# A change to a kernel

A Trainium2 kernel in raw Bass. Each change is traced through the code before it is run; then its result is given, and at the end why.

## The inputs

From the reference program:

~~~python
kernel_name = 'mk_early_fusion_d1_tok_img768_r4_19c204'
~~~

The reference program's inputs, by name, type and shape:

~~~text
x: float32 [16, 3, 96, 96]
txt: float32 [16, 77, 192]
L0_tok_proj_w: float32 [192, 768]
L0_tok_proj_b: float32 [192]
L0_attn_w_qkv: float32 [192, 576]
L0_attn_b_qkv: float32 [576]
L0_attn_scale: float32 [12]
L0_attn_w_proj: float32 [192, 192]
L0_attn_b_proj: float32 [192]
L0_ffn_posembed: float32 [16, 192]
L0_ffn_pos_w: float32 [192, 192]
L0_ffn_pos_b: float32 [192]
L0_ffn_gate_w: float32 [192, 192]
L0_ffn_gate_b: float32 [192]
L0_ffn_eg_w: float32 [16, 96, 192]
L0_ffn_eu_w: float32 [16, 96, 192]
L0_ffn_ed_w: float32 [16, 192, 192]
L0_ffn_sg_w: float32 [192, 384]
L0_ffn_su_w: float32 [192, 384]
L0_ffn_sd_w: float32 [384, 192]
L0_ffn_ln_g: float32 [192]
L0_ffn_ln_b: float32 [192]
L0_ffn_m1_w: float32 [192, 192]
L0_ffn_m1_b: float32 [192]
L0_ffn_m2_w: float32 [192, 192]
L0_ffn_m2_b: float32 [192]
~~~

## The kernel

This version passes the check below. Parts that the changes do not touch are left out, as marked.

~~~python
from contextlib import ExitStack
import concourse.bass as bass
from concourse import mybir
F32 = mybir.dt.float32
BF16 = mybir.dt.bfloat16
U16 = mybir.dt.uint16
U8 = mybir.dt.uint8
ALU = mybir.AluOpType
ACT = mybir.ActivationFunctionType
AX_X = mybir.AxisListType.X
IMAGES, CHANNELS, SIDE, PATCH = 16, 3, 96, 16
PATCHES = (SIDE // PATCH) ** 2
TEXT = 77
TOK = PATCHES + TEXT
TOKENS = IMAGES * TOK
PDIM = CHANNELS * PATCH * PATCH
PCH = PDIM // 128
D = 192
HALF = D // 2
HEADS, DH = 12, 16
HG = HEADS // 4
EXPERTS = 16
TOP = D // 2
ROUNDS = TOP // 8
SHARED = 2 * D
GRP = 4
BPT = EXPERTS // GRP
COLS = GRP * TOP
TILE = 128
OCT = 16
PER = TILE // OCT
LO, HI = 16, D // 16
STEP = 120
# ... lines 34 to 36 left out
LOW_P = 32
# ... lines 38 to 40 left out
EPS1, EPS2 = 1e-5, 1e-6
def build(nc, patches, txt, w_patch, b_patch, w_qk, scale, w_v, w_o, pos_t, w_pos, w_gate, b_gate, w_shared,
          w_sdown, w_exp, w_down, w_m1, w_m2, cols, ident_in, place_in, code_in, mask_in, out):
    tok_d = nc.dram_tensor("tok_d", [TOKENS, D], F32, kind="Internal").ap()
    norm_d = nc.dram_tensor("norm_d", [TOKENS, D], F32, kind="Internal").ap()
    normt_d = nc.dram_tensor("normt_d", [HALF, 2, TOKENS], F32, kind="Internal").ap()
    digit_d = nc.dram_tensor("digit_d", [2, 2, 2, TILE, COLS], BF16, kind="Internal").ap()
    with ExitStack() as ctx:
        def sb(name, shape, dt=F32):
            return ctx.enter_context(nc.sbuf_tensor(name, shape, dt))
        def sem(name):
            return ctx.enter_context(nc.semaphore(name))
        ident = sb("ident", [128, 128])
        wgate = sb("wgate", [HALF + 1, 2, EXPERTS, D])
        wshared = sb("wshared", [HALF, 2, 4, D])
        wsdown = sb("wsdown", [HALF, 4, D])
        wexp = sb("wexp", [TOP, EXPERTS, 2 * D])
        wdown = sb("wdown", [HALF, EXPERTS, 2, D])
        wm1 = sb("wm1", [HALF, 2, D])
        wm2 = sb("wm2", [HALF + 1, 2, D])
        colv = sb("colv", [HALF, 8])
        place = sb("place", [128, 16 + 128])
# ... lines 63 to 80 stand in the diff
        def sem(name):
# ... lines 82 to 91 stand in the diff
        pe_row = sb("pe_row", [EXPERTS, D])
        pe_col = sb("pe_col", [HALF, 2, EXPERTS])
        pstat = sb("pstat", [EXPERTS, 4])
        mask = sb("mask", [TOK, 4, TOK])
# ... lines 96 to 112 stand in the diff
        bst = sb("bst", [TOK, 6])
        mv = sb("mv", [TOK, 2])
        bst2 = sb("bst2", [TOK, 6])
        mv2 = sb("mv2", [TOK, 2])
        ve = sb("ve", [TOK, 2])
        rstd = sb("rstd", [TOK, 2])
        nmax = sb("nmax", [TOK, HEADS])
        rsum = sb("rsum", [TOK, HEADS])
        rinv = sb("rinv", [TOK, HEADS])
        early_in = sem("early_in")
        zeroed = sem("zeroed")
# ... lines 124 to 216 stand in the diff
                                 accum_out=pstat[:, 1:2]).then_inc(setup_act, 1)
# ... lines 218 to 253 stand in the diff
                wqk[:, :, 0:HG, :].rearrange("p k c (h d) -> p k (c h) d", h=4),
                wqk[:, :, 0:HG, :].rearrange("p k c (h d) -> p k (c h) d", h=4),
                bass.AP(tensor=scl[:].tensor, offset=scl[:].offset,
                        ap=[list(scl[:].ap[0]), [0, 2], [1, HEADS], [0, 32]]), ALU.mult).then_inc(setup_vec, 1)
            dve.wait_ge(setup_pe, 1)
            nc.vector.tensor_reduce(pstat[:, 0:1], ps[0:EXPERTS, 0, 0:D], AX_X, ALU.max, negate=True).then_inc(setup_vec, 1)
            dve.wait_ge(setup_act, 3)
# ... lines 261 to 309 stand in the diff
            for k in range(2):
# ... lines 311 to 317 stand in the diff
                                           ident[0:EXPERTS, 0:EXPERTS])
# ... lines 319 to 385 stand in the diff
PREPARE = 9
MISC_B, LOOK_B, XG_B, GU_B, Y_B, CODE_B = 0, 1, 3, 4, 5, 6
def units_of(m):
    first = [(0, None, 0), (1, None, 1)] if m == 0 else []
    return first + [(2 + GRP * m + j, GRP * m + j, None) for j in range(GRP)]
def unit_spots(m):
    n = len(units_of(m))
    return [3 + 3 * j for j in range(n)] if n == 4 else [2 + 2 * j for j in range(n)]
def gate_spots():
    return {3: (0, 0), 6: (0, 1), 11: (1, 0), 14: (1, 1)}
def experts(nc, sb, sem, tok_d, norm_d, normt_d, digit_d, out, ident, wgate, wshared, wsdown, wexp, wdown,
            wm1, wm2, colv, place, powers, codef, ps):
# ... lines 398 to 402 left out
    rows = sb("rows", [128, 2, OCT, COLS], BF16)
# ... lines 404 to 446 left out
    scaled, weighted, x_turned, xwt_ready = sem("scaled"), sem("weighted"), sem("x_turned"), sem("xwt_ready")
# ... lines 448 to 458 left out
    def steady(eng):
        eng.sem_inc(passed, 1)
    def slots(eng, slot):
        slot(0, 0, False)
        slot(0, 1, True)
        slot(0, 2, True)
        with eng.Fori(0, TILES - 2) as t:
            slot(t, 3, True)
            for g in range(3):
                slot(t + 1, g, True)
        slot(TILES - 2, 3, True)
        for g in range(BPT):
            slot(TILES - 1, g, True)
# ... lines 472 to 479 left out
    with nc.Block() as block:
        @block.sync
        def _(sp):
            def load_gate(t):
                sp.dma_start(nt_gate[0:HALF, :, :], normt_d[:, :, bass.ds(t * STEP, TILE)]).then_inc(nt_gate_in, 16)
                for j in range(PER):
                    src = norm_d[bass.ds(t * STEP + j * OCT, OCT), :].rearrange("o (hi lo) -> hi o lo", lo=LO)
                    sp.dma_start(hr[HI * j:HI * (j + 1), :, :], src).then_inc(hr_in, 16)
            def load_mlp(t):
                sp.dma_start(nt_mlp[:], normt_d[:, :, bass.ds(t * STEP, TILE)]).then_inc(nt_mlp_in, 16)
# ... lines 490 to 503 left out
            def slot(t, g, mlp):
                n, par = t * BPT + g, g % 2
                if g == 1 and not last_tile(t):
                    sp.wait_ge(gated, 2 * BPT * t + 2 * BPT)
                    steady(sp)
                    sp.wait_ge(split, t + 1)
                    steady(sp)
                    load_gate(t + 1)
                sp.wait_ge(coded, n + 1)
                steady(sp)
                sp.dma_start(digit_d[par].rearrange("a k p c -> p a k c"), dcode[:, par]).then_inc(digits_out, 16)
                sp.wait_ge(digits_out, 16 * n + 16)
                steady(sp)
                if not isinstance(n, int) or n >= 2:
                    sp.wait_ge(code_done, OCT * n - OCT)
                    steady(sp)
                for a in range(2):
                    sp.dma_start(rows[LOW_P * a:LOW_P * a + 2 * PER, par, :, :],
                                 digit_d[par, a].rearrange("k (t o) c -> (k t) o c", o=OCT)).then_inc(rows_in, 16)
                if g == 0 and mlp:
                    build_table(t, 1)
                if g == 2 and not last_tile(t):
                    sp.wait_ge(gate_up, UNITS * t + 2)
                    steady(sp)
                    load_mlp(t + 1)
                if g == 3:
                    sp.wait_ge(fin_ready, t)
                    steady(sp)
                    sp.dma_start(resid[:], tok_d[bass.ds(t * STEP, TILE), :]).then_inc(resid_in, 16)
                    if not last_tile(t):
                        build_table(t + 1, 0)
# ... lines 535 to 537 left out
        def _(dve):
            nc.vector.memset(nt_gate[HALF:HALF + 1, :, :], 1.0).then_inc(b_ones, 1)
            nc.vector.memset(st1[HALF:HALF + 1, :, :], 2.0).then_inc(b_ones, 1)
            nc.vector.memset(rows[:], 1.0).then_inc(b_ones, 1)
            nc.vector.memset(table[:], 0.0).then_inc(b_ones, 1)
            def slot(t, g, mlp):
                n, par = t * BPT + g, g % 2
                for pair in range(2):
                    dve.wait_ge(keys_ready, 2 * n + pair + 1)
# ... lines 547 to 551 left out
                    for r in range(ROUNDS):
                        at = slice(8 * r, 8 * r + 8)
                        for x, e in enumerate(two):
                            if r:
                                dve.wait_ge(chain, done - 1 + x)
                            nc.vector.max(vals[:, par, e, at], keys[:, g, e, :]).then_inc(chain, 1)
                        done += 2
                        for x, e in enumerate(two):
                            dve.wait_ge(chain, done - 1 + x)
# ... lines 561 to 706 left out
        def _(pool):
# ... lines 708 to 738 left out
            def slot(t, g, mlp):
                n, par = t * BPT + g, g % 2
                m = (g - 1) % BPT
                tm = t if g else t - 1
                units = units_of(m) if mlp else []
                spots = unit_spots(m)
                pool.wait_ge(weights_ready, n + 1)
                nc.gpsimd.tensor_tensor(einv[:, par, :], esum[:, par, :], powers[:, 4:8], ALU.pow).then_inc(inverted, 1)
                for o in range(OCT):
                    pool.wait_ge(looked_out, OCT * n + o + 1)
                    if mlp or o >= 4:
                        pool.wait_ge(placed, OCT * n + o - 3)
                    nc.gpsimd.tensor_tensor(picked[:, o % 4, :], looked_s[:, o % 4, :], code[:, o % 4, 1, :],
                                            ALU.mult).then_inc(picked_ready, 1)
                    if o == PREPARE and not (last_tile(t) and g == BPT - 1):
                        square(n + 1, 1 - par)
                    for (u, e, half), spot in zip(units, spots):
                        if spot == o:
                            hide(tm, u)
                    if g == 3 and not last_tile(t) and o in (1, 3, 5, 7):
                        split_part(t + 1, o // 2)
                    if g == 2 and mlp and o in FINAL_POOL and not (isinstance(t, int) and t == 0):
                        final(t - 1, FINAL_POOL[o])
                pool.wait_ge(scaled, n + 1)
                if mlp:
                    pool.wait_ge(x_turned, n)
                nc.gpsimd.tensor_tensor(xw[:], xs[:], ew[:, par], ALU.mult).then_inc(weighted, 1)
            def final(t, step):
# ... lines 767 to 778 left out
                if step == 2:
# ... lines 780 to 782 left out
                    nc.gpsimd.tensor_tensor(st1[0:HALF], zt[:], st1[0:HALF], ALU.add).then_inc(st1_ready, 1)
                if step == 3:
# ... lines 785 to 788 left out
                    nc.gpsimd.tensor_tensor(fin[:], m2s[:], resid[:], ALU.add).then_inc(fin_ready, 1)
                    pool.wait_ge(fin_ready, t + 1)
                    rows_out = TILE if last_tile(t) else STEP
                    pool.dma_start(out[bass.ds(t * STEP, rows_out), :], fin[0:rows_out, :]).then_inc(out_done, 16)
# ... lines 793 to 801 left out
        def _(pe):
            def gate(t, g, pair):
# ... lines 804 to 810 left out
                ins.then_inc(gated, 1)
            def make_code(n, par, o, first):
# ... lines 813 to 817 left out
                ins.then_inc(code_done, 1)
# ... lines 819 to 822 left out
            def look(n, o, first):
# ... lines 824 to 829 left out
                ins.then_inc(looked, 1)
# ... lines 831 to 836 left out
            def turn_x(n, t, g):
# ... lines 838 to 843 left out
                ins.then_inc(x_turned, 1)
            def up(tm, u, e, half):
# ... lines 846 to 861 left out
                ins.then_inc(gate_up, 1)
            def down(tm, u, e, half):
# ... lines 864 to 870 left out
                ins.then_inc(downed, 1)
            def final(t, step):
                if step == 0:
# ... lines 874 to 876 left out
                    ins.then_inc(y_turned, 1)
                if step == 1:
                    pe.wait_ge(zt_ready, t + 1)
                    for c in range(2):
                        for k in range(2):
                            ins = nc.tensor.matmul(ps[0:HALF, MISC_B, (2 + c) * TILE:(3 + c) * TILE],
                                                   wm1[:, k, c * HALF:(c + 1) * HALF], zt[:, k, :], start=(k == 0), stop=(k == 1))
                    ins.then_inc(m1_done, 1)
                if step == 2:
                    pe.wait_ge(st1_ready, t + 1)
                    for k in range(2):
                        ins = nc.tensor.matmul(ps[:, MISC_B, 0:D], st1[0:HALF + k, k, :], wm2[0:HALF + k, k, :],
                                               start=(k == 0), stop=(k == 1))
                    ins.then_inc(m2_done, 1)
            def slot(t, g, mlp):
                n, par = t * BPT + g, g % 2
# ... lines 893 to 899 left out
                for o in range(OCT):
# ... lines 901 to 905 left out
                    if o + 2 < OCT:
                        make_code(n, par, o + 2, False)
                    if o >= 3:
                        put(n, o - 3, not mlp)
                    if o in gates:
                        gb, pair = gates[o]
                        if gb == g - 1 and pair == 0 and mlp:
                            pe.wait_ge(xwt_ready, n)
                        gate(t + 1, gb, pair)
# ... lines 915 to 919 left out
                    if g == 2 and o in FINAL_PE and not (isinstance(t, int) and t == 0):
                        final(t - 1, FINAL_PE[o])
                more = not (last_tile(t) and g == BPT - 1)
                if more:
                    first_codes(n + 1, 1 - par, 0)
                put(n, OCT - 3, False)
                put(n, OCT - 2, False)
                if more:
                    first_codes(n + 1, 1 - par, 1)
# ... lines 929 to 935 left out
            for g in range(BPT):
                for pair in range(2):
                    gate(0, g, pair)
            first_codes(0, 0, 0)
            first_codes(0, 0, 1)
            slots(pe, slot)
            tm = TILES - 1
            turn_x(TILES * BPT - 1, TILES - 1, 3)
            rest_units = units_of(BPT - 1)
            for j, (u, e, half) in enumerate(rest_units):
                up(tm, u, e, half)
                if j:
                    down(tm, *rest_units[j - 1])
            down(tm, *rest_units[-1])
            for step in range(3):
                final(tm, step)
def kernel(**inputs):
    import numpy as np
    import concourse.bacc as _bacc
    from concourse import mybir as _mybir
# ... lines 956 to 963 stand in the diff
        return a
    side = SIDE // PATCH
    patches = g["x"].reshape(IMAGES, CHANNELS, side, PATCH, side, PATCH).transpose(0, 1, 3, 5, 2, 4)
    patches = patches.reshape(IMAGES, PCH, 128, PATCHES).transpose(0, 2, 1, 3)
    w_patch = g["L0_tok_proj_w"].T.reshape(PCH, 128, D).transpose(1, 0, 2)
    wqkv, bqkv = g["L0_attn_w_qkv"], g["L0_attn_b_qkv"]
    w_pad = np.zeros((D, 2 * HG, 4, 32), f32)
# ... lines 971 to 977 stand in the diff
        cols[0:HALF, 2 * j:2 * j + 2] = g[name].reshape(2, HALF).T
    cols[:, 8] = -0.5
    cols[:, 12:16] = -1.0
    code = np.zeros((128, 2, 128), f32)
    for a, n in enumerate((HI, LO)):
        for c in range(PER * n):
            at = LOW_P * a + c // n
            code[at, a, c], code[at + PER, a, c], code[LOW_P * a + 2 * PER, a, c] = -1.0, 2.0 * (c % n), 1.0 - (c % n) ** 2
    place = (np.arange(16 + 128)[None, :] == OCT * (p[:, None] // LO) + OCT - 1).astype(f32)
    mask = np.zeros((TOK, 4, TOK), f32)
    mask[np.arange(1, TOK), :, np.arange(1, TOK)] = MASKED
# ... lines 989 to 996 stand in the diff
        w_sdown=g["L0_ffn_sd_w"].reshape(4, HALF, D).transpose(1, 0, 2),
        w_exp=np.concatenate([g["L0_ffn_eg_w"], g["L0_ffn_eu_w"]], axis=2).transpose(1, 0, 2),
        w_down=g["L0_ffn_ed_w"].reshape(EXPERTS, 2, HALF, D).transpose(2, 0, 1, 3),
        w_m1=halves(g["L0_ffn_m1_w"]), w_m2=halves(g["L0_ffn_m2_w"], g["L0_ffn_m2_b"]), cols=cols,
        ident_in=np.eye(128, dtype=f32), place_in=place, code_in=code, mask_in=mask)
    nc = _bacc.Bacc("TRN2", target_bir_lowering=False, num_devices=1)
    args, maps = {}, {}
    for name, a in arrays.items():
        a = np.ascontiguousarray(a)
        maps[f"in_{name}"] = a
        args[name] = nc.dram_tensor(f"in_{name}", a.shape, _mybir.dt.from_np(a.dtype), kind="ExternalInput").ap()
# ... lines 1008 to 1010 left out
    return r.results[0]["out_0"].reshape(IMAGES, TOK, D)
~~~

## The check

Each version is built for the chip and then run in the instruction-level simulator with its race detector on. The run must end, and the outputs must be finite and agree with the reference within bounds. A version can fail by a data race, a semaphore race, a deadlock, NaN or inf, wrong values, a read of memory that it has not written, or a refusal by the build. The simulator fills memory that was never written with NaN and refuses most reads of bytes that still belong to an earlier tile.

## Change 1, to the kernel above

~~~diff
--- before.py
+++ after.py
@@ -63,18 +63,16 @@
         powers = sb("powers", [128, 8])
         codef = sb("codef", [128, 2, 128])
         ps = ctx.enter_context(nc.psum_tensor("ps", [128, 8, 512], F32))
-        consts_in = sem("consts_in")
-        stored = sem("stored")
-        consts = [(ident, ident_in), (wshared, w_shared), (wsdown, w_sdown), (wexp, w_exp), (wdown, w_down),
-                  (wm1, w_m1), (wm2, w_m2), (colv, cols[0:HALF, 0:8]), (place, place_in),
-                  (powers, cols[:, 8:16]), (codef, code_in)]
-        CONSTS = 16 * len(consts)
+        late_in = sem("late_in")
+        late = [(wshared, w_shared), (wsdown, w_sdown), (wexp, w_exp), (wdown, w_down), (wm1, w_m1), (wm2, w_m2),
+                (colv, cols[0:HALF, 0:8]), (place, place_in), (codef, code_in)]
         attention(nc, patches, txt, w_patch, b_patch, w_qk, scale, w_v, w_o, pos_t, w_pos, w_gate, b_gate, mask_in,
-                  tok_d, norm_d, normt_d, ident, wgate, powers, ps, consts, consts_in, CONSTS, stored)
+                  tok_d, norm_d, normt_d, ident, wgate, powers, ps, late, late_in,
+                  [(ident, ident_in), (powers, cols[:, 8:16])])
         experts(nc, sb, sem, tok_d, norm_d, normt_d, digit_d, out, ident, wgate, wshared, wsdown, wexp, wdown,
                 wm1, wm2, colv, place, powers, codef, ps)
 def attention(nc, patches, txt, w_patch, b_patch, w_qk, scale, w_v, w_o, pos_t, w_pos, w_gate, b_gate, mask_in,
-              tok_d, norm_d, normt_d, ident, wgate, powers, ps, consts, consts_in, CONSTS, stored):
+              tok_d, norm_d, normt_d, ident, wgate, powers, ps, late, late_in, early_consts):
     with ExitStack() as ctx:
         def sb(name, shape, dt=F32):
             return ctx.enter_context(nc.sbuf_tensor(name, shape, dt))
@@ -82,10 +80,10 @@
             return ctx.enter_context(nc.semaphore(name))
         wpatch = sb("wpatch", [128, PCH, D])
         bpatch = sb("bpatch", [1, D])
-        wqk = sb("wqk", [HALF + 1, 2, 2 * HG, 128])
-        scl = sb("scl", [HALF + 1, HG, 4])
-        wv = sb("wv", [HALF + 1, 2, D])
-        wo = sb("wo", [HALF + 1, 2, D])
+        wqk = sb("wqk", [128, 2, 2 * HG, 128])
+        scl = sb("scl", [128, HG, 4])
+        wv = sb("wv", [128, 2, D])
+        wo = sb("wo", [128, 2, D])
         post = sb("post", [HALF + 1, 2, EXPERTS])
         wpos = sb("wpos", [HALF + 1, 2, D])
         gatew = sb("gatew", [HALF, 2, D])
@@ -96,17 +94,18 @@
         maskb = sb("maskb", [TOK, 4, TOK], BF16)
         identb = sb("identb", [128, 128], BF16)
         ones = sb("ones", [1, 128])
-        patch = sb("patch", [128, PCH, PATCHES])
-        h = sb("h", [TOK, D])
+        patch = sb("patch", [128, 2, PCH, PATCHES])
+        h = sb("h", [TOK, 2, D])
+        hkept = sb("hkept", [TOK, 2, D])
         xn = sb("xn", [TOK, D])
-        xt = sb("xt", [HALF + 1, 2, TOK])
+        xt = sb("xt", [128, 2, TOK])
         qt = sb("qt", [128, HG, TOK])
         kz = sb("kz", [128, HG, 4, TOK])
         v = sb("v", [TOK, D])
         prob = sb("prob", [TOK, HEADS, TOK])
         probt = sb("probt", [TOK, HEADS, TOK])
         o = sb("o", [TOK, D])
-        ot = sb("ot", [HALF + 1, 2, TOK])
+        ot = sb("ot", [128, 2, TOK])
         h2 = sb("h2", [TOK, D])
         hs = sb("hs", [TOK, D])
         hst = sb("hst", [HALF, 2, TOK])
@@ -124,93 +123,123 @@
         setup_pe = sem("setup_pe")
         setup_vec = sem("setup_vec")
         setup_act = sem("setup_act")
-        patch_in = sem("patch_in")
-        text_in = sem("text_in")
-        embedded = sem("embedded")
-        tokens_ready = sem("tokens_ready")
-        stats1 = sem("stats1")
-        var1 = sem("var1")
-        ve1 = sem("ve1")
-        rstd1 = sem("rstd1")
-        normed = sem("normed")
-        transposed = sem("transposed")
-        xt_ready = sem("xt_ready")
-        qkv_done = sem("qkv_done")
-        q_ready = sem("q_ready")
-        k_ready = sem("k_ready")
-        v_ready = sem("v_ready")
-        scored = sem("scored")
-        max_ready = sem("max_ready")
+        patch_in, text_in = sem("patch_in"), sem("text_in")
+        embedded, tokens_ready, kept = sem("embedded"), sem("tokens_ready"), sem("kept")
+        stats1, var1, ve1, rstd1, normed = sem("stats1"), sem("var1"), sem("ve1"), sem("rstd1"), sem("normed")
+        x_turned, xt_ready = sem("x_turned"), sem("xt_ready")
+        q_done, q_ready = sem("q_done"), sem("q_ready")
+        k_done, k_ready = sem("k_done"), sem("k_ready")
+        v_done, v_ready = sem("v_done"), sem("v_ready")
+        scored, max_ready = sem("scored"), sem("max_ready")
         probs = sem("probs")
         probs_turned = sem("probs_turned")
-        turned_act = sem("turned_act")
-        turned_vec = sem("turned_vec")
-        mixed = sem("mixed")
-        rinv_ready = sem("rinv_ready")
-        o_ready = sem("o_ready")
-        ot_ready = sem("ot_ready")
-        projected = sem("projected")
-        h2_ready = sem("h2_ready")
-        stats2 = sem("stats2")
-        var2 = sem("var2")
-        ve2 = sem("ve2")
-        rstd2 = sem("rstd2")
-        hs_ready = sem("hs_ready")
-        hst_ready = sem("hst_ready")
-        tok_out = sem("tok_out")
-        norm_out = sem("norm_out")
-        normt_out = sem("normt_out")
-        early = [(wpatch, w_patch), (bpatch, b_patch), (wqk, w_qk), (scl, scale), (wv, w_v), (wo, w_o),
-                 (post, pos_t), (wpos, w_pos), (gatew, w_gate), (mask, mask_in),
-                 (wgate, b_gate)]
-        EARLY = 16 * (len(early))
+        turned_act, turned_vec = sem("turned_act"), sem("turned_vec")
+        mixed, rinv_ready, o_ready = sem("mixed"), sem("rinv_ready"), sem("o_ready")
+        o_turned, ot_ready = sem("o_turned"), sem("ot_ready")
+        projected, h2_ready = sem("projected"), sem("h2_ready")
+        stats2, var2, ve2, rstd2, hs_ready = sem("stats2"), sem("var2"), sem("ve2"), sem("rstd2"), sem("hs_ready")
+        hs_turned, hst_ready = sem("hs_turned"), sem("hst_ready")
+        tok_out, norm_out, normt_out = sem("tok_out"), sem("norm_out"), sem("normt_out")
         passed = sem("passed")
+        EMBED_B, Q_B, K_B, SCORE_B, OUT_B = 0, 1, 2, 3, 6
+        early = early_consts + [(wpatch, w_patch), (bpatch, b_patch), (wqk, w_qk), (scl, scale), (wv, w_v), (wo, w_o),
+                                (post, pos_t), (wpos, w_pos), (gatew, w_gate), (mask, mask_in), (wgate, b_gate)]
+        EARLY = 16 * len(early)
         def steady(eng):
             eng.sem_inc(passed, 1)
+        def slots(eng, slot):
+            slot(0, 0, 0, None, None)
+            slot(1, 1, 1, 0, None)
+            with eng.Fori(0, (IMAGES - 2) // 2) as pair:
+                for par in range(2):
+                    k = pair * 2 + 2 + par
+                    slot(k, par, k, k - 1, k - 2)
+            slot(IMAGES, 0, None, IMAGES - 1, IMAGES - 2)
+            slot(IMAGES + 1, 1, None, None, IMAGES - 1)
+        def later(i):
+            return not (isinstance(i, int) and i == 0)
+        def turn_view(bank):
+            return ps[0:HALF, bank, 256:512].rearrange("p (k j) -> p k j", k=2)[:, :, 0:TOK]
+        def out_view(k=None):
+            return ps[0:HALF, OUT_B, 0:256].rearrange("p (k j) -> p k j", k=2)[:, :, 0:TOK]
+        def heads_view(bank):
+            return bank.rearrange("p (c j) -> p c j", c=HG)
+        def quad_view(c):
+            return ps[0:TOK, SCORE_B + c, 0:4 * TOK].rearrange("p (h j) -> p h j", h=4)
         block = ctx.enter_context(nc.Block())
         @block.sync
         def _(sp):
+            def load(a, par):
+                if not isinstance(a, int) or a >= 2:
+                    sp.wait_ge(embedded, a - 1)
+                    steady(sp)
+                sp.dma_start(patch[:, par], patches[a]).then_inc(patch_in, 16)
+                if not isinstance(a, int) or a >= 2:
+                    sp.wait_ge(kept, a - 1)
+                    steady(sp)
+                    sp.wait_ge(normed, a - 1)
+                    steady(sp)
+                sp.dma_start(h[PATCHES:TOK, par, :], txt[a]).then_inc(text_in, 16)
             for dst, src in early:
                 if dst is scl:
-                    sp.dma_start(scl[:], bass.AP(tensor=scale.tensor, offset=0, ap=[[0, HALF + 1], [4, HG], [1, 4]])).then_inc(early_in, 16)
+                    sp.dma_start(scl[:], bass.AP(tensor=scale.tensor, offset=0, ap=[[0, 128], [4, HG], [1, 4]])).then_inc(early_in, 16)
                 elif dst is wgate:
                     sp.dma_start(wgate[HALF:HALF + 1, 1, :, :],
                                  bass.AP(tensor=b_gate.tensor, offset=0, ap=[[0, 1], [0, EXPERTS], [1, D]])).then_inc(early_in, 16)
                 else:
                     sp.dma_start(dst[:], src).then_inc(early_in, 16)
-            for dst, src in consts:
-                sp.dma_start(dst[:], src).then_inc(consts_in, 16)
-            with sp.Fori(0, IMAGES) as i:
-                sp.wait_ge(embedded, i)
-                sp.dma_start(patch[:], patches[i]).then_inc(patch_in, 16)
-                sp.wait_ge(h2_ready, i)
-                sp.dma_start(h[PATCHES:TOK, :], txt[i]).then_inc(text_in, 16)
-                sp.wait_ge(h2_ready, i + 1)
-                sp.dma_start(tok_d[bass.ds(i * TOK, TOK), :], h2[:]).then_inc(tok_out, 16)
-                sp.wait_ge(hs_ready, i + 1)
-                sp.dma_start(norm_d[bass.ds(i * TOK, TOK), :], hs[:]).then_inc(norm_out, 16)
-                sp.wait_ge(hst_ready, i + 1)
-                steady(sp)
-                sp.dma_start(normt_d[:, :, bass.ds(i * TOK, TOK)], hst[:]).then_inc(normt_out, 16)
+            load(0, 0)
+            for dst, src in late:
+                sp.dma_start(dst[:], src).then_inc(late_in, 16)
+            def slot(k, par, a, b, c):
+                if a is not None and not (isinstance(a, int) and a == IMAGES - 1):
+                    load(a + 1, 1 - par)
+                if c is not None:
+                    sp.wait_ge(h2_ready, c + 1)
+                    steady(sp)
+                    sp.dma_start(tok_d[bass.ds(c * TOK, TOK), :], h2[:]).then_inc(tok_out, 16)
+                    sp.wait_ge(hs_ready, c + 1)
+                    steady(sp)
+                    sp.dma_start(norm_d[bass.ds(c * TOK, TOK), :], hs[:]).then_inc(norm_out, 16)
+                    sp.wait_ge(hst_ready, c + 1)
+                    steady(sp)
+                    sp.dma_start(normt_d[:, :, bass.ds(c * TOK, TOK)], hst[:]).then_inc(normt_out, 16)
+            slot(0, 0, 0, None, None)
+            slot(1, 1, 1, 0, None)
+            with sp.Fori(0, (IMAGES - 4) // 2) as pair:
+                for par in range(2):
+                    k = pair * 2 + 2 + par
+                    slot(k, par, k, k - 1, k - 2)
+            for k in range(IMAGES - 2, IMAGES + 2):
+                slot(k, k % 2, k if k < IMAGES else None, k - 1, k - 2)
             sp.wait_ge(tok_out, 16 * IMAGES)
             sp.wait_ge(norm_out, 16 * IMAGES)
             sp.wait_ge(normt_out, 16 * IMAGES)
+            sp.wait_ge(late_in, 16 * len(late))
         @block.gpsimd
         def _(pool):
             nc.gpsimd.memset(kz[:], 0.0).then_inc(zeroed, 1)
-            pool.wait_ge(consts_in, CONSTS)
-            with pool.Fori(0, IMAGES) as i:
-                for n, (var, ready, done, eps, m) in enumerate(((var1, ve1, rstd1, EPS1, mv), (var2, ve2, rstd2, EPS1, mv2))):
-                    pool.wait_ge(var, i + 1)
+            pool.wait_ge(early_in, EARLY)
+            def spread(i, n, var, ready, done, m):
+                pool.wait_ge(var, i + 1)
+                steady(pool)
+                nc.gpsimd.tensor_scalar(ve[:, n:n + 1], m[:, 1:2], 1.0, EPS1, ALU.mult, ALU.add).then_inc(ready, 1)
+                pool.wait_ge(ready, i + 1)
+                nc.gpsimd.tensor_tensor(rstd[:, n:n + 1], ve[:, n:n + 1], powers[0:TOK, 0:1], ALU.pow).then_inc(done, 1)
+            def slot(k, par, a, b, c):
+                if a is not None:
+                    spread(a, 0, var1, ve1, rstd1, mv)
+                if c is not None:
+                    spread(c, 1, var2, ve2, rstd2, mv2)
+                if a is not None:
+                    pool.wait_ge(normed, a + 1)
                     steady(pool)
-                    nc.gpsimd.tensor_scalar(ve[:, n:n + 1], m[:, 1:2], 1.0, eps, ALU.mult, ALU.add).then_inc(ready, 1)
-                    pool.wait_ge(ready, i + 1)
-                    nc.gpsimd.tensor_tensor(rstd[:, n:n + 1], ve[:, n:n + 1], powers[0:TOK, 0:1], ALU.pow).then_inc(done, 1)
+                    nc.gpsimd.tensor_copy(hkept[:, par, :], h[:, par, :]).then_inc(kept, 1)
+            slots(pool, slot)
         @block.scalar
         def _(act):
             act.wait_ge(early_in, EARLY)
             nc.scalar.activation(maskb[:], mask[:], ACT.Copy).then_inc(setup_act, 1)
-            act.wait_ge(consts_in, CONSTS)
             nc.scalar.activation(identb[:], ident[:], ACT.Copy).then_inc(setup_act, 1)
             act.wait_ge(setup_vec, 2)
             nc.scalar.activation(pe_row[:], ps[0:EXPERTS, 0, 0:D], ACT.Exp, bias=pstat[:, 0:1],
@@ -218,36 +247,45 @@
             act.wait_ge(setup_pe, 2)
             nc.scalar.activation(pe_col[:], ps[0:HALF, 1, 0:2 * EXPERTS].rearrange("p (c e) -> p c e", c=2),
                                  ACT.Copy).then_inc(setup_act, 1)
-            with act.Fori(0, IMAGES) as i:
-                act.wait_ge(embedded, i + 1)
-                act.wait_ge(h2_ready, i)
-                nc.scalar.activation(h[0:PATCHES, :], ps[0:PATCHES, 0, 0:D], ACT.Copy).then_inc(tokens_ready, 1)
-                act.wait_ge(transposed, 3 * i + 1)
-                nc.scalar.activation(xt[0:HALF, :, :], turn_view(ps), ACT.Copy).then_inc(xt_ready, 1)
-                act.wait_ge(qkv_done, 3 * i + 2)
-                for j in range(2):
-                    nc.scalar.activation(kz[32 * j:32 * j + 32, :, j, :], heads_view(ps[32 * j:32 * j + 32, 3, 0:HG * TOK]),
-                                         ACT.Copy).then_inc(k_ready, 1)
-                act.wait_ge(qkv_done, 3 * i + 3)
-                nc.scalar.activation(v[:], ps[0:TOK, 4, 0:D], ACT.Copy).then_inc(v_ready, 1)
-                act.wait_ge(max_ready, i + 1)
-                for hd in range(HEADS):
-                    ins = nc.scalar.activation(prob[:, hd, :], ps[0:TOK, 5 + hd // 4, (hd % 4) * TOK:(hd % 4 + 1) * TOK],
-                                               ACT.Exp, bias=nmax[:, hd:hd + 1], accum_out=rsum[:, hd:hd + 1])
-                    if hd % 4 == 3:
-                        ins.then_inc(probs, 1)
-                for c in (0, 2):
-                    act.wait_ge(probs_turned, 3 * i + c + 1)
-                    nc.scalar.activation(probt[:, 4 * c:4 * c + 4, :], quad_view(ps, 2 + c), ACT.Copy).then_inc(turned_act, 1)
-                act.wait_ge(transposed, 3 * i + 2)
-                nc.scalar.activation(ot[0:HALF, :, :], turn_view(ps), ACT.Copy).then_inc(ot_ready, 1)
-                act.wait_ge(transposed, 3 * i + 3)
-                act.wait_ge(normt_out, 16 * i)
-                nc.scalar.activation(hst[:], turn_view(ps), ACT.Copy).then_inc(hst_ready, 1)
+            def slot(k, par, a, b, c):
+                if a is not None:
+                    act.wait_ge(embedded, a + 1)
+                    if not isinstance(a, int) or a >= 2:
+                        act.wait_ge(kept, a - 1)
+                        act.wait_ge(normed, a - 1)
+                    nc.scalar.activation(h[0:PATCHES, par, :], ps[0:PATCHES, EMBED_B, 0:D], ACT.Copy).then_inc(tokens_ready, 1)
+                if c is not None:
+                    act.wait_ge(o_turned, c + 1)
+                    nc.scalar.activation(ot[0:HALF, :, :], out_view(), ACT.Copy).then_inc(ot_ready, 1)
+                if a is not None:
+                    act.wait_ge(x_turned, a + 1)
+                    nc.scalar.activation(xt[0:HALF, :, :], turn_view(EMBED_B), ACT.Copy).then_inc(xt_ready, 1)
+                if b is not None:
+                    act.wait_ge(max_ready, b + 1)
+                    for hd in range(HEADS):
+                        ins = nc.scalar.activation(prob[:, hd, :],
+                                                   ps[0:TOK, SCORE_B + hd // 4, (hd % 4) * TOK:(hd % 4 + 1) * TOK],
+                                                   ACT.Exp, bias=nmax[:, hd:hd + 1], accum_out=rsum[:, hd:hd + 1])
+                        if hd % 4 == 3:
+                            ins.then_inc(probs, 1)
+                if c is not None:
+                    act.wait_ge(hs_turned, c + 1)
+                    if later(c):
+                        act.wait_ge(normt_out, 16 * c)
+                    nc.scalar.activation(hst[:], out_view(), ACT.Copy).then_inc(hst_ready, 1)
+                if b is not None:
+                    act.wait_ge(probs_turned, 3 * b + 3)
+                    nc.scalar.activation(probt[:, 8:12, :], quad_view(2), ACT.Copy).then_inc(turned_act, 1)
+                if a is not None:
+                    act.wait_ge(v_done, a + 1)
+                    if b is not None:
+                        act.wait_ge(mixed, b + 1)
+                    nc.scalar.activation(v[:], ps[0:TOK, EMBED_B, 0:D], ACT.Copy).then_inc(v_ready, 1)
+            slots(act, slot)
         @block.vector
         def _(dve):
-            nc.vector.memset(xt[HALF:HALF + 1, :, :], 1.0).then_inc(zeroed, 1)
-            nc.vector.memset(ot[HALF:HALF + 1, :, :], 1.0).then_inc(zeroed, 1)
+            nc.vector.memset(xt[HALF:128, :, :], 1.0).then_inc(zeroed, 1)
+            nc.vector.memset(ot[HALF:128, :, :], 1.0).then_inc(zeroed, 1)
             nc.vector.memset(ones[:], 1.0).then_inc(zeroed, 1)
             dve.wait_ge(early_in, EARLY)
             nc.vector.tensor_tensor(
@@ -261,49 +299,63 @@
             nc.vector.reciprocal(pstat[:, 2:3], pstat[:, 1:2]).then_inc(setup_vec, 1)
             dve.wait_ge(setup_vec, 3)
             nc.vector.tensor_scalar(pe_row[:], pe_row[:], pstat[:, 2:3], None, ALU.mult).then_inc(setup_vec, 1)
+            def stats(i, src, bstats, m, counted, var):
+                nc.vector.bn_stats(bstats[:], src).then_inc(counted, 1)
+                dve.wait_ge(counted, i + 1)
+                steady(dve)
+                nc.vector.bn_aggr(m[:], bstats[:]).then_inc(var, 1)
+            def norm(i, src, m, done, n, dst, ready):
+                dve.wait_ge(done, i + 1)
+                nc.vector.tensor_scalar(dst[:], src, m[:, 0:1], rstd[:, n:n + 1], ALU.subtract, ALU.mult).then_inc(ready, 1)
+            def slot(k, par, a, b, c):
+                if a is not None:
+                    dve.wait_ge(tokens_ready, a + 1)
+                    dve.wait_ge(text_in, 16 * a + 16)
+                    stats(a, h[:, par, :], bst, mv, stats1, var1)
+                    norm(a, h[:, par, :], mv, rstd1, 0, xn, normed)
+                if b is not None:
+                    dve.wait_ge(scored, b + 1)
+                    nc.vector.tensor_reduce(nmax[:], ps[0:TOK, SCORE_B:SCORE_B + HG, 0:4 * TOK].rearrange("p c (h j) -> p c h j", h=4),
+                                            AX_X, ALU.max, negate=True).then_inc(max_ready, 1)
+                if c is not None:
+                    dve.wait_ge(projected, c + 1)
+                    dve.wait_ge(kept, c + 1)
+                    if later(c):
+                        dve.wait_ge(tok_out, 16 * c)
+                    nc.vector.tensor_tensor(h2[:], ps[0:TOK, OUT_B, 256:256 + D], hkept[:, par, :], ALU.add).then_inc(h2_ready, 1)
+                    dve.wait_ge(h2_ready, c + 1)
+                    stats(c, h2[:], bst2, mv2, stats2, var2)
+                if a is not None:
+                    dve.wait_ge(q_done, a + 1)
+                    nc.vector.tensor_copy(qt[:], ps[:, Q_B, 0:HG * TOK].rearrange("p (c j) -> p c j", c=HG)).then_inc(q_ready, 1)
+                if c is not None:
+                    if later(c):
+                        dve.wait_ge(norm_out, 16 * c)
+                    norm(c, h2[:], mv2, rstd2, 1, hs, hs_ready)
+                if a is not None:
+                    dve.wait_ge(k_done, a + 1)
+                    for j in range(4):
+                        ins = nc.vector.tensor_copy(kz[32 * j:32 * j + 32, :, j, :], heads_view(ps[32 * j:32 * j + 32, K_B, 0:HG * TOK]))
+                        ins.then_inc(k_ready, 1)
+                if b is not None:
+                    for c4 in range(2):
+                        dve.wait_ge(probs_turned, 3 * b + c4 + 1)
+                        nc.vector.tensor_copy(probt[:, 4 * c4:4 * c4 + 4, :], quad_view(c4)).then_inc(turned_vec, 1)
+                    dve.wait_ge(probs, 3 * b + 3)
+                    nc.vector.reciprocal(rinv[:], rsum[:]).then_inc(rinv_ready, 1)
+                    dve.wait_ge(rinv_ready, b + 1)
+                    dve.wait_ge(mixed, b + 1)
+                    nc.vector.tensor_tensor(o[:].rearrange("p (h d) -> p h d", h=HEADS),
+                                            ps[0:TOK, SCORE_B, 0:D].rearrange("p (h d) -> p h d", h=HEADS),
+                                            bass.AP(tensor=rinv[:].tensor, offset=rinv[:].offset,
+                                                    ap=[list(rinv[:].ap[0]), [1, HEADS], [0, DH]]),
+                                            ALU.mult).then_inc(o_ready, 1)
+            slots(dve, slot)
             dve.wait_ge(setup_act, 4)
             for e in range(EXPERTS):
                 for k in range(2):
                     nc.vector.tensor_scalar(wgate[0:HALF, k, e, :], gatew[:, k, :], pe_col[:, k, e:e + 1], None,
                                             ALU.mult).then_inc(setup_vec, 1)
-            with dve.Fori(0, IMAGES) as i:
-                def norm(src, bstats, m, stats, var, done, n, dst, ready):
-                    nc.vector.bn_stats(bstats[:], src[:]).then_inc(stats, 1)
-                    dve.wait_ge(stats, i + 1)
-                    steady(dve)
-                    nc.vector.bn_aggr(m[:], bstats[:]).then_inc(var, 1)
-                    dve.wait_ge(done, i + 1)
-                    nc.vector.tensor_scalar(dst[:], src[:], m[:, 0:1], rstd[:, n:n + 1], ALU.subtract,
-                                            ALU.mult).then_inc(ready, 1)
-                dve.wait_ge(tokens_ready, i + 1)
-                dve.wait_ge(text_in, 16 * i + 16)
-                norm(h, bst, mv, stats1, var1, rstd1, 0, xn, normed)
-                dve.wait_ge(qkv_done, 3 * i + 1)
-                nc.vector.tensor_copy(qt[:], ps[:, 2, 0:HG * TOK].rearrange("p (c j) -> p c j", c=HG)).then_inc(q_ready, 1)
-                dve.wait_ge(qkv_done, 3 * i + 2)
-                for j in range(2, 4):
-                    nc.vector.tensor_copy(kz[32 * j:32 * j + 32, :, j, :],
-                                          heads_view(ps[32 * j:32 * j + 32, 3, 0:HG * TOK])).then_inc(k_ready, 1)
-                dve.wait_ge(scored, i + 1)
-                nc.vector.tensor_reduce(nmax[:], ps[0:TOK, 5:8, 0:4 * TOK].rearrange("p c (h j) -> p c h j", h=4),
-                                        AX_X, ALU.max, negate=True).then_inc(max_ready, 1)
-                dve.wait_ge(probs_turned, 3 * i + 2)
-                nc.vector.tensor_copy(probt[:, 4:8, :], quad_view(ps, 3)).then_inc(turned_vec, 1)
-                dve.wait_ge(probs, 3 * i + 3)
-                nc.vector.reciprocal(rinv[:], rsum[:]).then_inc(rinv_ready, 1)
-                dve.wait_ge(rinv_ready, i + 1)
-                dve.wait_ge(mixed, i + 1)
-                nc.vector.tensor_tensor(o[:].rearrange("p (h d) -> p h d", h=HEADS),
-                                        ps[0:TOK, 0, 0:D].rearrange("p (h d) -> p h d", h=HEADS),
-                                        bass.AP(tensor=rinv[:].tensor, offset=rinv[:].offset,
-                                                ap=[list(rinv[:].ap[0]), [1, HEADS], [0, DH]]),
-                                        ALU.mult).then_inc(o_ready, 1)
-                dve.wait_ge(projected, i + 1)
-                dve.wait_ge(tok_out, 16 * i)
-                nc.vector.tensor_tensor(h2[:], ps[0:TOK, 0, 256:256 + D], h[:], ALU.add).then_inc(h2_ready, 1)
-                dve.wait_ge(h2_ready, i + 1)
-                dve.wait_ge(norm_out, 16 * i)
-                norm(h2, bst2, mv2, stats2, var2, rstd2, 1, hs, hs_ready)
         @block.tensor
         def _(pe):
             pe.wait_ge(early_in, EARLY)
@@ -311,7 +363,6 @@
                 last = nc.tensor.matmul(ps[0:EXPERTS, 0, 0:D], post[0:HALF + k, k, :], wpos[0:HALF + k, k, :],
                                         start=(k == 0), stop=(k == 1))
             last.then_inc(setup_pe, 1)
-            pe.wait_ge(consts_in, CONSTS)
             pe.wait_ge(setup_vec, 4)
             for k in range(2):
                 last = nc.tensor.transpose(ps[0:HALF, 1, EXPERTS * k:EXPERTS * (k + 1)], pe_row[:, HALF * k:HALF * (k + 1)],
@@ -319,67 +370,82 @@
             last.then_inc(setup_pe, 1)
             pe.wait_ge(setup_act, 4)
             pe.wait_ge(zeroed, 4)
-            with pe.Fori(0, IMAGES) as i:
-                def turn(src):
+            def turn(src, bank, at):
+                for k in range(2):
+                    last = nc.tensor.transpose(ps[0:HALF, bank, at + 128 * k:at + 128 * k + TOK], src[:, HALF * k:HALF * (k + 1)],
+                                               ident[0:TOK, 0:TOK])
+                return last
+            def turn_probs(b, c):
+                pe.wait_ge(probs, 3 * b + c + 1)
+                for j in range(4):
+                    last = nc.tensor.transpose(ps[0:TOK, SCORE_B + c, j * TOK:(j + 1) * TOK], prob[:, 4 * c + j, :],
+                                               ident[0:TOK, 0:TOK])
+                last.then_inc(probs_turned, 1)
+            def project_heads(w, bank, done):
+                for c in range(HG):
                     for k in range(2):
-                        last = nc.tensor.transpose(ps[0:HALF, 1, 128 * k:128 * k + TOK], src[:, HALF * k:HALF * (k + 1)],
-                                                   ident[0:TOK, 0:TOK])
-                    last.then_inc(transposed, 1)
-                pe.wait_ge(patch_in, 16 * i + 16)
-                pe.wait_ge(h2_ready, i)
-                for c in range(PCH):
-                    nc.tensor.matmul(ps[0:PATCHES, 0, 0:D], patch[:, c, :], wpatch[:, c, :], start=(c == 0), stop=False)
-                nc.tensor.matmul(ps[0:PATCHES, 0, 0:D], ones[0:1, 0:PATCHES], bpatch[:], start=False,
-                                 stop=True).then_inc(embedded, 1)
-                pe.wait_ge(normed, i + 1)
-                pe.wait_ge(hst_ready, i)
-                turn(xn)
-                pe.wait_ge(xt_ready, i + 1)
-                for w in range(2):
-                    for c in range(HG):
-                        for k in range(2):
-                            last = nc.tensor.matmul(ps[:, 2 + w, c * TOK:(c + 1) * TOK], wqk[0:HALF + k, k, HG * w + c, :],
-                                                    xt[0:HALF + k, k, :], start=(k == 0), stop=(k == 1))
-                    last.then_inc(qkv_done, 1)
-                for k in range(2):
-                    last = nc.tensor.matmul(ps[0:TOK, 4, 0:D], xt[0:HALF + k, k, :], wv[0:HALF + k, k, :],
-                                            start=(k == 0), stop=(k == 1))
-                last.then_inc(qkv_done, 1)
-                for c in range(HG):
-                    nc.tensor.matmul(ps[0:TOK, 5 + c, 0:4 * TOK], identb[0:TOK, 0:TOK], maskb[:], start=True, stop=False)
-                pe.wait_ge(q_ready, i + 1)
-                pe.wait_ge(k_ready, 4 * i + 4)
-                for c in range(HG):
-                    last = nc.tensor.matmul(ps[0:TOK, 5 + c, 0:4 * TOK], qt[:, c, :], kz[:, c, :, :], start=False, stop=True)
-                last.then_inc(scored, 1)
-                pe.wait_ge(v_ready, i + 1)
-                for c in range(HG):
-                    pe.wait_ge(probs, 3 * i + c + 1)
-                    for j in range(4):
-                        last = nc.tensor.transpose(ps[0:TOK, 2 + c, j * TOK:(j + 1) * TOK], prob[:, 4 * c + j, :],
-                                                   ident[0:TOK, 0:TOK])
-                    last.then_inc(probs_turned, 1)
-                pe.wait_ge(turned_act, 2 * i + 2)
-                pe.wait_ge(turned_vec, i + 1)
-                for hd in range(HEADS):
-                    last = nc.tensor.matmul(ps[0:TOK, 0, hd * DH:(hd + 1) * DH], probt[:, hd, :], v[:, hd * DH:(hd + 1) * DH],
-                                            start=True, stop=True)
-                last.then_inc(mixed, 1)
-                pe.wait_ge(o_ready, i + 1)
-                turn(o)
-                pe.wait_ge(ot_ready, i + 1)
-                for k in range(2):
-                    last = nc.tensor.matmul(ps[0:TOK, 0, 256:256 + D], ot[0:HALF + k, k, :], wo[0:HALF + k, k, :],
-                                            start=(k == 0), stop=(k == 1))
-                last.then_inc(projected, 1)
-                pe.wait_ge(hs_ready, i + 1)
-                turn(hs)
-def turn_view(ps):
-    return ps[0:HALF, 1, 0:256].rearrange("p (k j) -> p k j", k=2)[:, :, 0:TOK]
-def heads_view(bank):
-    return bank.rearrange("p (c j) -> p c j", c=HG)
-def quad_view(ps, bank):
-    return ps[0:TOK, bank, 0:4 * TOK].rearrange("p (h j) -> p h j", h=4)
+                        last = nc.tensor.matmul(ps[:, bank, c * TOK:(c + 1) * TOK], wqk[:, k, HG * w + c, :], xt[:, k, :],
+                                                start=(k == 0), stop=(k == 1))
+                last.then_inc(done, 1)
+            def slot(k, par, a, b, c):
+                if a is not None:
+                    pe.wait_ge(patch_in, 16 * a + 16)
+                    if later(a):
+                        pe.wait_ge(v_ready, a)
+                    for ch in range(PCH):
+                        nc.tensor.matmul(ps[0:PATCHES, EMBED_B, 0:D], patch[:, par, ch, :], wpatch[:, ch, :], start=(ch == 0),
+                                         stop=False)
+                    nc.tensor.matmul(ps[0:PATCHES, EMBED_B, 0:D], ones[0:1, 0:PATCHES], bpatch[:], start=False,
+                                     stop=True).then_inc(embedded, 1)
+                if c is not None:
+                    pe.wait_ge(o_ready, c + 1)
+                    if later(c):
+                        pe.wait_ge(hst_ready, c)
+                    turn(o, OUT_B, 0).then_inc(o_turned, 1)
+                if b is not None:
+                    if later(b):
+                        pe.wait_ge(o_ready, b)
+                    for q in range(HG):
+                        nc.tensor.matmul(ps[0:TOK, SCORE_B + q, 0:4 * TOK], identb[0:TOK, 0:TOK], maskb[:], start=True, stop=False)
+                    pe.wait_ge(q_ready, b + 1)
+                    pe.wait_ge(k_ready, 4 * b + 4)
+                    for q in range(HG):
+                        last = nc.tensor.matmul(ps[0:TOK, SCORE_B + q, 0:4 * TOK], qt[:, q, :], kz[:, q, :, :], start=False,
+                                                stop=True)
+                    last.then_inc(scored, 1)
+                if c is not None:
+                    pe.wait_ge(ot_ready, c + 1)
+                    for k2 in range(2):
+                        last = nc.tensor.matmul(ps[0:TOK, OUT_B, 256:256 + D], ot[:, k2, :], wo[:, k2, :], start=(k2 == 0),
+                                                stop=(k2 == 1))
+                    last.then_inc(projected, 1)
+                if a is not None:
+                    pe.wait_ge(normed, a + 1)
+                    turn(xn, EMBED_B, 256).then_inc(x_turned, 1)
+                    pe.wait_ge(xt_ready, a + 1)
+                    project_heads(0, Q_B, q_done)
+                    project_heads(1, K_B, k_done)
+                if b is not None:
+                    turn_probs(b, 0)
+                if a is not None:
+                    for k2 in range(2):
+                        last = nc.tensor.matmul(ps[0:TOK, EMBED_B, 0:D], xt[:, k2, :], wv[:, k2, :], start=(k2 == 0), stop=(k2 == 1))
+                    last.then_inc(v_done, 1)
+                if b is not None:
+                    turn_probs(b, 1)
+                if c is not None:
+                    pe.wait_ge(hs_ready, c + 1)
+                    turn(hs, OUT_B, 0).then_inc(hs_turned, 1)
+                if b is not None:
+                    turn_probs(b, 2)
+                    pe.wait_ge(turned_act, b + 1)
+                    pe.wait_ge(turned_vec, 2 * b + 2)
+                    pe.wait_ge(v_ready, b + 1)
+                    for hd in range(HEADS):
+                        last = nc.tensor.matmul(ps[0:TOK, SCORE_B, hd * DH:(hd + 1) * DH], probt[:, hd, :],
+                                                v[:, hd * DH:(hd + 1) * DH], start=True, stop=True)
+                    last.then_inc(mixed, 1)
+            slots(pe, slot)
 FINAL_ACT = {1: 0, 3: 1, 5: 2, 8: 3, 12: 4}
 FINAL_PE = {4: 0, 7: 1, 11: 2}
 FINAL_POOL = {0: 0, 2: 1, 9: 2, 13: 3}
@@ -956,8 +1022,8 @@
     from concourse.bass_utils import run_bass_kernel_spmd as _run
     g = {k: np.asarray(v) for k, v in inputs.items()}
     f32 = np.float32
-    def halves(w, b=None):
-        a = np.zeros((HALF + (b is not None), 2, w.shape[1]), f32)
+    def halves(w, b=None, rows=None):
+        a = np.zeros((rows or HALF + (b is not None), 2, w.shape[1]), f32)
         a[0:HALF, 0], a[0:HALF, 1] = w[0:HALF], w[HALF:D]
         if b is not None:
             a[HALF, 1] = b
@@ -971,7 +1037,7 @@
     b_pad = np.zeros((2 * HG, 4, 32), f32)
     w_pad[..., 0:DH] = wqkv[:, 0:2 * D].reshape(D, 2 * HG, 4, DH)
     b_pad[..., 0:DH] = bqkv[0:2 * D].reshape(2 * HG, 4, DH)
-    w_qk = halves(w_pad.reshape(D, -1), b_pad.reshape(-1)).reshape(HALF + 1, 2, 2 * HG, 128)
+    w_qk = halves(w_pad.reshape(D, -1), b_pad.reshape(-1), 128).reshape(128, 2, 2 * HG, 128)
     p = np.arange(128)
     cols = np.zeros((128, 16), f32)
     for j, name in enumerate(("L0_ffn_m1_b", "L0_ffn_ln_g", "L0_ffn_ln_b")):
@@ -989,8 +1055,8 @@
     pos_t = halves(g["L0_ffn_posembed"].T, np.ones(EXPERTS, f32))
     arrays = dict(
         patches=patches, txt=g["txt"], w_patch=w_patch, b_patch=g["L0_tok_proj_b"][None, :], w_qk=w_qk,
-        scale=g["L0_attn_scale"], w_v=halves(wqkv[:, 2 * D:], bqkv[2 * D:]),
-        w_o=halves(g["L0_attn_w_proj"], g["L0_attn_b_proj"]),
+        scale=g["L0_attn_scale"], w_v=halves(wqkv[:, 2 * D:], bqkv[2 * D:], 128),
+        w_o=halves(g["L0_attn_w_proj"], g["L0_attn_b_proj"], 128),
         pos_t=pos_t, w_pos=halves(g["L0_ffn_pos_w"], g["L0_ffn_pos_b"]), w_gate=halves(g["L0_ffn_gate_w"]),
         b_gate=g["L0_ffn_gate_b"],
         w_shared=halves(np.concatenate([g["L0_ffn_sg_w"], g["L0_ffn_su_w"]], axis=1)).reshape(HALF, 2, 4, D),
~~~

### Trace

1. Hunks in order.
- Outer build: `consts` splits into `late` (9 entries, `late_in`) and `early_consts` (ident, powers). `stored` and `consts_in` go.
- Buffers: wqk, scl, wv, wo, xt, ot grow to 128 partitions. `patch` and `h` get two halves, and `hkept` is new.
- Semaphores: `transposed` becomes `x_turned`, `o_turned`, `hs_turned`; `qkv_done` becomes `q_done`, `k_done`, `v_done`; `kept` is new. Banks become EMBED 0, Q 1, K 2, SCORE 3..5, OUT 6.
- Engines: SP, Pool, ACT, DVE and PE run a three-stage pipeline (a, b, c). DVE takes all kz copies and probt quads 0 and 1, and its wgate multiplies move behind the slots.
- Host: `halves` pads to 128 rows.

2. Space. patch adds 864 bytes, h 768, hkept 1536, about 3.2 KiB per partition. The outer tensors form about 88 KB and the attention tensors about 50 KB, far below 208 KiB.

3. Padding. Do xt rows 96..127, now 1.0, add anything false? `np.zeros((rows or ...` zeroes those weight rows, except the bias at row HALF, half 1. Half 0 row 96 is zero. The memset covers `xt[HALF:128]`, 32 partitions from 96. scl's AP brings 128 partitions with `[0, 128]`, so the in-place scaling has every row.

4. Removed waits. PE dropped `consts_in`; its transpose reads ident, now in `early`, under `pe.wait_ge(early_in, EARLY)` with EARLY = 16*13. ACT's identb follows the same wait. Pool's powers follow its own early wait. The late tensors are first used in experts, and SP ends with `sp.wait_ge(late_in, 16 * len(late))`. `zeroed` still receives 1 + 3 = 4. kz copies follow `k_done`, which follows PE's zeroed wait.

5. Trips. `slots`: k=0 (a=0), k=1 (a=1,b=0), Fori of 7 gives k=2..15, then (b=15,c=14), then (c=15). c=14 has par 0 and c=15 par 1, as when they were a. SP: Fori of 6 gives k=2..13, then 14..17; k=14 loads image 15 and k=15 loads nothing. All counts agree.

6. Input buffers. load(2,0) waits embedded 1, kept 1, normed 1: image 0 was multiplied, copied and normalised. For load(9): 8, 8, 8, so image 7 is through. ACT's write of `h[0:PATCHES, par]` for a=9 waits kept 8 and normed 8. Both writers are held off.

7. Is `hkept[:, par]` overwritten too early? In slot k=5, Pool writes image 5 into half 1 while DVE must read image 3 there. DVE raises normed 6 before the h2 addition, so that wait alone would be short. Pool first runs `spread(c, 1, var2, ...)`, waiting var2 >= 4, which DVE raises after `dve.wait_ge(h2_ready, c + 1)`. The read is complete by then.

8. PSUM bank 0. Embed(a) waits `v_ready` a, so v(a-1) is copied out. The xn turn waits normed, behind ACT's token copy. The v matmul follows `xt_ready`. The turn's columns end at 256+128+113 = 497, below 512.

9. Banks 3..5. Mask matmuls for b wait o_ready b; banks 4 and 5 were released by turned_act b and turned_vec 2b before mixed(b-1). Turning probs(b,c) waits probs 3b+c+1, which covers ACT's bank and, through max_ready, DVE's reduction. Mixing into bank 3 waits both probt copies. The flags clear one bank and no other group is open there.

10. Bank 6. o turn(c) waits hst_ready c; projection waits ot_ready c+1; hs turn waits hs_ready c+1, after DVE read columns 256..447. Each pair of engines is kept apart.

11. SBUF reuse.
- xn(a): DVE waited q_done a in the previous slot, behind the xn turn.
- xt(a): x_turned a+1 follows the v matmul of a-1.
- v(a): `act.wait_ge(mixed, b + 1)`.
- rsum(b): max_ready b+1 lies after DVE's reciprocal of b-1.
- nmax(b): DVE waited probs 3b earlier.
- hs(c): norm_out 16c, and PE's turn of hs(c-1) precedes mixed of the previous slot, which DVE awaited; for c=15 that is slot 16 with b=15.
- h2 and hst: tok_out 16c and normt_out 16c.
- mv and rstd: var and rstd waits alternate.

12. Deadlock. Slot 5: ACT does tokens 5, ot 3, xt 5, exp 4, hst 3, probt 4, v 5. PE does embed 5, turn o 3, scores 4, projection 3, turn xn 5, q, k, probs 4.0, v, probs 4.1, turn hs 3, probs 4.2, mix 4. DVE does norm 5, max 4, h2 3, stats 3, qt 5, hs 3, kz 5, probt, o 4. Each wait points at an item earlier in another list or in a previous slot. Pool waits var2 before normed; DVE's h2(3) needs kept 4, made two slots earlier. SP's load(6) needs kept 5, from slot 4. Nothing circles.

13. Is `patch_in` shared by DMAs in flight? load(0) and load(1) are issued with no wait between them, and PE waits 16 for image 0. In the loop, load(a) needs only image a-2 consumed, so DMAs a-1 and a overlap; `text_in` is the same. The Trainium skill's DMA page says increments of two in-flight DMAs on one semaphore can jointly meet the earlier threshold, so on silicon this is a real hazard. Whether the detector flags it for one issuing queue is not printed. In experts, rows for n are issued after `code_done, OCT * n - OCT`, which frees only slot n-2, so `rows_in` seems to carry two generations as well; the lines behind `coded` are left out, so this does not settle it.

14. wgate. The last DVE multiplies carry `setup_vec` increments with no wait; experts' PE reads wgate in its own Block. Whatever joins the blocks orders this; `setup_act` 4 holds at that point, so the operands exist. A residual risk.

15. Operands. Pool touches only SBUF (h, hkept, mv, ve). h2's addition has one PSUM input. kz copies start at 0, 32, 64, 96. All legal.

16. Weighing. No certain fault appears in values, memory order or progress. The riskiest new access is Pool's copy into hkept, closed by the var2 wait of `spread`. The leading doubt is step 13, a possible semaphore race, with wgate behind it. The forecast is a pass, with C as the main alternative.

Verdict before the run: it passes the check (chance of passing: 70 in 100).

### Result

The version failed with a semaphore race.

~~~text
SemaphoreRace: PE (I-693) waits for semaphore $106 patch_in >= 16, which can be met by SP (I-65) (incremented it to 16) and also by SP (I-76) (incremented it to 32): on hardware the wait may pass after either.
~~~

## Trying a fix

Step 13 found this: PE's `patch_in` >= 16 for image 0 can be met by SP's I-65, `load(0, 0)`, or I-76, the next load, raising it to 32. `text_in` has the same slip. Each load must wait for its predecessor's full count.

~~~diff
--- before.py
+++ after.py
@@ -174,4 +174,7 @@
                     sp.wait_ge(embedded, a - 1)
                     steady(sp)
+                if later(a):
+                    sp.wait_ge(patch_in, 16 * a)
+                    steady(sp)
                 sp.dma_start(patch[:, par], patches[a]).then_inc(patch_in, 16)
                 if not isinstance(a, int) or a >= 2:
@@ -179,4 +182,7 @@
                     steady(sp)
                     sp.wait_ge(normed, a - 1)
+                    steady(sp)
+                if later(a):
+                    sp.wait_ge(text_in, 16 * a)
                     steady(sp)
                 sp.dma_start(h[PATCHES:TOK, par, :], txt[a]).then_inc(text_in, 16)
~~~

Before load a, exactly a earlier loads have raised each semaphore, so `16 * a` is reachable and orders the new increments after those that PE and DVE count. Both input halves and the loads ahead remain. The waits need only DMAs already issued, so no cycle arises, and no space is added. The `tok_out`, `norm_out` and `normt_out` increments already follow their waits. What remains is a fault elsewhere that this message hid. Chance of passing: 86 in 100.

The patched version passed the check.

The run confirms that the message is gone and the check passes; the patched version was not run on a chip. The patch cures the fault: load a is issued only after `16 * a`, so its increments follow those that PE and DVE count. It gives up having two patch loads, or two text loads, in flight together, and a waiting SP also holds back its stores. No run tested the `text_in` hunk alone. The "must" in the try is stricter than the rule, since an order after the consumer's wait for the earlier load would also do.

## Why change 1 failed

An increment that a wait did not count is safe when it is ordered after the wait, or after the increments that the wait counted. The Trainium skill's DMA page gives the ground: a DMA's +16 arrives as separate engine completions, so two DMAs in flight on one semaphore can fill the earlier count together. A chip would be harmed too: PE could multiply `patch[:, 0]` before all of it has landed.

Before the change the first kind of order held. SP did `sp.wait_ge(embedded, i)` before image i's patch load, and PE raised `embedded` only after its own patch wait. The text load waited `h2_ready` i, which DVE raised after its text wait.

The trace in hindsight. Step 13 found the place and the true hazard, and then left it open because "Whether the detector flags it for one issuing queue is not printed". The Trainium skill settles that one issuing queue gives no such order: completion is not FIFO per issuing engine. The check lists a semaphore race as a failure. Step 16 then ranked this as a doubt beside a forecast of a pass.

The comparison with `rows_in` could settle nothing, as the step says, because its deciding lines are left out; the removed lines of the diff gave a better one. Step 6 checked buffer reuse for the two loads and not their completion counts. Step 14's wgate doubt is no fault the check reports: the patched version keeps those lines. Step 2 has a harmless slip: its three additions make 3168 bytes, which is 3.1 KiB and not 3.2.

To carry over. When a load is prefetched one image ahead into a second buffer half, check whether the next DMA on that semaphore can be issued before the consumer's wait for the previous one has passed and before the previous DMA's full count has arrived; if it can, a single counting semaphore is a race, even from one issuing queue.
